# A change to a kernel

A Trainium2 kernel in raw Bass. Each change is traced through the code before it is run; then its result is given, and at the end why.

## The inputs

From the reference program:

~~~python
kernel_name = 'mk_adaln_d4_jaxref_r8_b0ee57'
~~~

The reference program's inputs, by name, type and shape:

~~~text
L0_attn_x: float32 [2, 1024, 128]
L0_attn_in_proj_w: float32 [4, 384, 128]
L0_attn_in_proj_b: float32 [4, 384]
L0_attn_out_proj_w: float32 [4, 128, 128]
L0_attn_out_proj_b: float32 [4, 128]
L0_attn_ffn1_w: float32 [4, 512, 128]
L0_attn_ffn1_b: float32 [4, 512]
L0_attn_ffn2_w: float32 [4, 128, 512]
L0_attn_ffn2_b: float32 [4, 128]
L0_attn_ln1_w: float32 [4, 128]
L0_attn_ln1_b: float32 [4, 128]
L0_attn_ln2_w: float32 [4, 128]
L0_attn_ln2_b: float32 [4, 128]
L0_attn_final_w: float32 [128]
L0_attn_final_b: float32 [128]
L0_ffn_gate_w: float32 [16, 128]
L0_ffn_expert_w: float32 [16, 128, 128]
L0_ffn_expert_b: float32 [16, 128]
L0_c: float32 [2, 128]
L0_wmod: float32 [128, 768]
L1_attn_Wq: float32 [128, 128]
L1_attn_bq: float32 [128]
L1_attn_Wk: float32 [128, 128]
L1_attn_bk: float32 [128]
L1_attn_Wv: float32 [128, 128]
L1_attn_bv: float32 [128]
L1_attn_Wo: float32 [128, 128]
L1_attn_bo: float32 [128]
L1_attn_nrope_freq: float32 [1]
L1_ffn_router_w: float32 [8, 128]
L1_ffn_router_bias: float32 [8]
L1_ffn_sw1: float32 [128, 256]
L1_ffn_sw3: float32 [128, 256]
L1_ffn_sw2: float32 [256, 128]
L1_ffn_ew1: float32 [8, 128, 128]
L1_ffn_ew2: float32 [8, 128, 128]
L1_c: float32 [2, 128]
L1_wmod: float32 [128, 768]
L2_attn_diff: float32 [4, 128, 128]
L2_attn_h_in_proj_w: float32 [512, 128]
L2_attn_h_conv_w: float32 [256, 4]
L2_attn_h_conv_b: float32 [256]
L2_attn_h_x_proj_w: float32 [40, 256]
L2_attn_h_dt_proj_w: float32 [256, 8]
L2_attn_h_dt_proj_b: float32 [256]
L2_attn_h_A_log: float32 [256, 16]
L2_attn_h_D_param: float32 [256]
L2_attn_h_out_proj_w: float32 [128, 256]
L2_attn_d_in_proj_w: float32 [512, 128]
L2_attn_d_conv_w: float32 [256, 4]
L2_attn_d_conv_b: float32 [256]
L2_attn_d_x_proj_w: float32 [40, 256]
L2_attn_d_dt_proj_w: float32 [256, 8]
L2_attn_d_dt_proj_b: float32 [256]
L2_attn_d_A_log: float32 [256, 16]
L2_attn_d_D_param: float32 [256]
L2_attn_d_out_proj_w: float32 [128, 256]
L2_ffn_gate_w: float32 [8, 128]
L2_ffn_gate_b: float32 [8]
L2_ffn_w1: float32 [8, 128, 128]
L2_ffn_b1: float32 [8, 128]
L2_ffn_w2: float32 [8, 128, 128]
L2_ffn_b2: float32 [8, 128]
L2_ffn_w3: float32 [8, 128, 128]
L2_ffn_b3: float32 [8, 128]
L2_c: float32 [2, 128]
L2_wmod: float32 [128, 768]
L3_attn_Wq: float32 [128, 128]
L3_attn_bq: float32 [128]
L3_attn_Wk: float32 [128, 128]
L3_attn_bk: float32 [128]
L3_attn_Wv: float32 [128, 128]
L3_attn_bv: float32 [128]
L3_attn_Wo: float32 [128, 128]
L3_attn_bo: float32 [128]
L3_ffn_router_w1: float32 [128, 128]
L3_ffn_router_w2: float32 [128, 16]
L3_ffn_w1: float32 [16, 128, 256]
L3_ffn_w2: float32 [16, 128, 256]
L3_ffn_w3: float32 [16, 256, 128]
L3_c: float32 [2, 128]
L3_wmod: float32 [128, 768]
~~~

## The kernel

This version passes the check below. Parts that the changes do not touch are left out, as marked.

~~~python
from contextlib import ExitStack, contextmanager
import numpy as np
import concourse.bass as bass
from concourse import mybir
F32 = mybir.dt.float32
BF16 = mybir.dt.bfloat16
U32 = mybir.dt.uint32
ALU = mybir.AluOpType
ACT = mybir.ActivationFunctionType
AX_X = mybir.AxisListType.X
P = 128
B, T = 2, 1024
# ... lines 13 to 291 left out
class Plan:
    S1_NS, DVE_FIX, PV_SWITCH = 0.42, 70, 200
    def __init__(self, layers, ffn, rotate, slots):
# ... lines 295 to 297 left out
        self.NT = len(self.tasks)
        self.kbs = [4 * half + 4 for _, _, half, _ in self.tasks]
        self.slot, self.use = [], []
        seen = [0, 0]
        for _, _, half, _ in self.tasks:
            self.slot.append(seen[half] % slots[half])
            self.use.append(seen[half] // slots[half])
# ... lines 305 to 313 left out
    def lay_first(self):
        self.first = [(tau, *piece) for tau in range(self.NT) for piece in self.pieces(tau)]
        self.task_first, self.task_end, at = [], [], 0
        for tau in range(self.NT):
            self.task_first.append(at)
            at += len(self.pieces(tau))
            self.task_end.append(at)
        cost = [hi - lo + self.DVE_FIX for _, _, _, lo, hi in self.first]
        self.reach = [0]
        for c in cost:
            self.reach.append(self.reach[-1] + c)
        self.group_cost = self.reach[-1] / (self.NT / 2)
# ... lines 326 to 343 left out
    def lay_steps(self):
# ... lines 345 to 395 left out
        def add(task=None, t=None, units=(), first=(0, 0), cost=0.0):
# ... lines 397 to 403 left out
            self.steps.append(dict(task=task, t=t, units=list(units), first=first, side=side, end=now))
        while at[0] < len(items[0]):
            add(cost=0.3)
        steps = [(tau, t) for tau in range(self.NT) for t in range(self.kbs[tau])]
        weight = []
        for tau, t in steps:
            units, width = self.units_of(tau, t)
            weight.append(sum(len(u) * width + self.DVE_FIX for u in units))
        per_group = sum(weight) / (self.NT / 2)
# ... lines 413 to 421 left out
        def due_turns(k):
            nonlocal turned
            out = []
            while turned < self.NT and (k >= self.task_end[turned] + TURN_LAG or k == len(self.first)):
                out.append(("turn", turned))
# ... lines 427 to 434 left out
        done = 0.0
        weighing = True
        for st, (tau, t) in enumerate(steps):
            units, width = self.units_of(tau, t)
            lo, rows = k, []
            for u in units:
                done += (len(u) * width + self.DVE_FIX) / per_group
                k = target(done)
                rows.append(("exp", tau, u, k))
# ... lines 444 to 448 left out
            if t == self.kbs[tau] - 1 and tau % NGRP == NGRP - 1:
# ... lines 450 to 452 left out
        assert k == len(self.first) and turned == self.NT
        self.count()
    def count(self):
# ... lines 456 to 461 left out
        for s, step in enumerate(self.steps):
# ... lines 463 to 473 left out
            if step["task"] is not None:
                self.step_index[(step["task"], step["t"])] = st
                self.step_of[(step["task"], step["t"])] = s
# ... lines 477 to 480 left out
            if step["task"] is not None:
# ... lines 482 to 501 left out
        for tau in range(self.NT):
            total += 4
            self.splits.append(total)
            self.split_at.setdefault(first_step[self.task_end[tau] - 1], []).append(tau)
# ... lines 506 to 518 left out
        for tau in range(self.NT):
            l, b, half, g = self.tasks[tau]
            duty.setdefault(self.turn_step[tau] + 1, []).append((0, "rows", tau))
            saved = self.last_core
            if tau + 1 < self.NT:
                saved = self.step_of[(tau + 1, 1)]
                self.saves.setdefault(saved, []).append(tau)
            duty.setdefault(saved + 1, []).append((1, "out", tau))
            if g == NGRP - 1:
                c = tau // NGRP
                duty.setdefault(later(saved, O_TIMES[0]), []).append((2, "heads", c))
                self.recip_at.setdefault(later(saved, O_TIMES[1]), []).append(c)
                duty.setdefault(later(saved, O_TIMES[2]), []).append((2, "recips", c))
                duty.setdefault(later(saved, O_TIMES[3]), []).append((2, "spread", c))
                self.norm_at.setdefault(later(saved, O_TIMES[4]), []).append(c)
            q = tau // NGRP
            s = max(part_step[("q", q)], part_step[("k", q)]) + 3
            if self.use[tau]:
                self.prior[tau] = latest[(half, self.slot[tau])]
                s = max(s, self.step_of[(self.prior[tau], self.kbs[self.prior[tau]] - 1)] + 1)
            latest[(half, self.slot[tau])] = tau
            s = max(s, earlier(first_step[self.task_first[tau]], STACK_AHEAD))
            duty.setdefault(s, []).append((4, "stack", tau))
        for x, s in part_step.items():
            duty.setdefault(s + 2, []).append((3, "part", x))
        for l in range(1, self.layers):
            s = side_step[("down1", 4 * (l - 1) + 3)] + 1 if l >= 2 else 0
            duty.setdefault(s, []).append((5, "weights", l))
# ... lines 547 to 552 left out
def decoder(nc, M, D, F, W=None):
    SLOTS = F.slots
    plan = Plan(F.layers, F.ffn, F.rotate, SLOTS)
# ... lines 556 to 559 left out
    with ExitStack() as tmp:
# ... lines 561 to 601 left out
        with phase(nc, *names, "cleared", "ones_set", "first_ready", "first_done", "max_split", "s2_ready", "unit_done",
# ... lines 603 to 710 left out
            def _(pe):
# ... lines 712 to 732 left out
                        pe.wait_ge(rows_in[half][s], 48 * (plan.use[tau] + 1))
                    if v >= RING:
                        pe.wait_ge(unit_done, v - RING + 1)
                    a, w, diag = place(tau, t)
                    n = len(heads)
                    bank = M.ps[:, S2_BANK + v % RING, 0:n * w]
                    if n > 1:
                        pe.matmul(bank.rearrange("p (j q) -> p j q", j=n)[:, :, 0:P], M.identb[:],
                                  M.mask_kq[:].unsqueeze(1).to_broadcast([P, n, P]), start=True, stop=False)
                    for x, j in enumerate(heads):
                        for lo in range(0, w, P if n > 1 else w):
                            hi = lo + (P if n > 1 else w)
                            mm = pe.matmul(bank[:, x * w + lo:x * w + hi],
                                           kst[half][0:S2_ROWS, s, t // 4, j, t % 4 * P:(t % 4 + 1) * P],
                                           qst[half][0:S2_ROWS, s, j, a + lo:a + hi], start=n == 1,
                                           stop=x == n - 1 and hi == w and (n > 1 or not diag))
                    if n == 1 and diag:
                        mm = pe.matmul(bank[:, 0:P], M.identb[:], M.mask_kq[:], start=False, stop=True)
                    mm.then_inc(s2_ready, 1)
                def weigh(tau, t):
                    l, b, half, g = tasks[tau]
                    st = plan.step_index[(tau, t)]
                    pe.wait_ge(unit_done, plan.unit_exp_end[(tau, t)] + 1)
                    if t == 0:
                        pe.wait_ge(side_free, plan.v_side[tau // NGRP] + 1)
                        if tau:
                            pe.wait_ge(o_saved, tau)
                        else:
                            pe.wait_ge(cleared, 1)
                            pe.wait_ge(ones_set, 3)
                    a, w, diag = place(tau, t)
                    for j in range(GROUP):
                        mm = pe.matmul(M.ps[32 * j:32 * j + DH + 1, O_BANK, a:CH], v_of(l, b, t)[:, GROUP * g + j, :],
                                       prob[:, st % PROB_STEPS, j, a:CH], start=t == 0, stop=t == plan.kbs[tau] - 1)
                    mm.then_inc(pv_done, 1)
                def side(name, q, n, m):
                    l = q // 4
                    out = M.ps[:, SIDE, :]
                    pe.wait_ge(side_free, m)
                    if name == "proj":
                        pe.wait_ge(o_normed, q - 3)
                        pe.matmul(out, col(l - 1, "wo"), o_all[:, q % 2, :], start=True, stop=True).then_inc(side_ready, 1)
                    elif name == "mean":
                        pe.matmul(out, M.mean[:], z(q), start=True, stop=True).then_inc(side_ready, 1)
                    elif name == "var":
                        pe.wait_ge(squared, n + 1)
                        for blk in range(4):
                            mm = pe.matmul(out[:, blk:blk + 1], sqr[:, n % 2, blk * P:(blk + 1) * P], M.mean[:, 0:1],
                                           start=True, stop=True)
                        mm.then_inc(side_ready, 1)
                    elif name == "bcast":
                        pe.wait_ge(rstd_ready, n + 1)
                        for blk in range(4):
                            mm = pe.matmul(out[:, blk * P:(blk + 1) * P],
                                           rstd[:, n % 2, blk:blk + 1].to_broadcast([P, P]), M.ident[:],
                                           start=True, stop=True)
                        mm.then_inc(side_ready, 1)
                    elif name[:2] == "up":
                        f = int(name[2])
                        pe.wait_ge(normed, n + 1)
                        pe.matmul(out, col(l - 1, "w1")[:, f * P:(f + 1) * P], h_of(n), start=True,
                                  stop=True).then_inc(side_ready, 1)
                    elif name == "down0":
                        pe.wait_ge(gelu_done, q - 3)
                        for f in range(2):
                            pe.matmul(out, col(l - 1, "w2")[:, f * P:(f + 1) * P], hid[:, f, :], start=f == 0, stop=False)
                    elif name == "down1":
                        for f in range(2, 4):
                            mm = pe.matmul(out, col(l - 1, "w2")[:, f * P:(f + 1) * P], hid[:, f, :], start=False,
                                           stop=f == 3)
                        mm.then_inc(side_ready, 1)
                    else:
                        if F.weights_at(l):
                            pe.wait_ge(weights_in, F.weights_at(l))
                        pe.wait_ge(normed, n + 1)
                        if name == "v":
                            for blk in range(4):
                                mm = pe.matmul(out[:, blk * P:(blk + 1) * P], h_of(n)[:, blk * P:(blk + 1) * P],
                                               col(l, "wv"), start=True, stop=True)
                            mm.then_inc(side_ready, 1)
# ... lines 813 to 819 stand in the diff
                    for x, (kind, tau, heads, upto) in enumerate(units):
                        if kind == "turn":
                            turn(step["units_at"] + x, tau)
                        else:
                            second(step["units_at"] + x, tau, step["t"], heads)
                        while k < upto and step["task"] is not None:
                            first(k)
                            k += 1
                        if step["side"] and step["task"] is not None and x == step["side_after"]:
                            side(*step["side"], step["m"])
                    if step["task"] is None and step["side"]:
                        side(*step["side"], step["m"])
                    while k < last:
# ... lines 833 to 843 stand in the diff
                    tau, j, i, lo, hi = plan.first[k]
                    half = tasks[tau][2]
                    at = j * 4 + i - 4 * half
                    w = hi - lo
                    dve.wait_ge(first_ready, k + 1)
                    if k == plan.task_first[tau] and tau >= 3:
                        dve.wait_ge(max_split, plan.splits[tau - 3])
                    if hi < (i + 1) * P:
                        dve.reduce_max(rowmax[:, tau % 3, 0, at:at + 1], M.ps[:, k % RING, 0:w],
                                       AX_X).then_inc(first_done, 1)
                    else:
                        start, seen = -3.0e38, k - 2
                        if lo:
                            start = rowmax[:, tau % 3, 0, at:at + 1]
                            seen = max(seen, plan.piece_at[(tau, j, i, 0)] + 1)
                        if seen > 0:
                            dve.wait_ge(first_done, seen)
                        dve.tensor_tensor_reduce(
                            out=junk[:, k % 3, 0:w], in0=M.ps[:, k % RING, 0:w], in1=M.mask_row[:, T - w:T], scale=1.0,
                            scalar=start, op0=ALU.add, op1=ALU.max,
                            accum_out=rowmax[:, tau % 3, 1, at:at + 1]).then_inc(first_done, 1)
                def side(name, q, n, m):
                    l = q // 4
                    ps = M.ps[:, SIDE, :]
                    dve.wait_ge(side_ready, m + 1)
                    if name == "proj" and F.gain:
                        if q >= 6:
                            dve.wait_ge(x_added, q - 5)
                        dve.tensor_scalar(update[:, q % 2, :], ps, col(l - 1, "bo"), F.gain(q // 2 % 2), ALU.add,
                                          ALU.mult).then_inc(side_free, 1)
                    elif name == "proj":
                        dve.scalar_tensor_tensor(z(q), ps, col(l - 1, "bo"), z(q), ALU.add, ALU.add).then_inc(side_free, 1)
                    elif name == "mean":
                        dve.tensor_tensor(cen(n), z(q), ps, ALU.subtract).then_inc(side_free, 1)
                    elif name == "var":
                        dve.tensor_scalar(var_[:, n % 2, :], ps[:, 0:4], LN_EPS, None, ALU.add).then_inc(side_free, 1)
                    elif name == "bcast":
                        dve.tensor_tensor(sqr[:, n % 2, :], cen(n), ps, ALU.mult).then_inc(side_free, 1)
                    elif name[:2] == "up":
                        f = int(name[2])
                        dve.tensor_scalar(hid[:, f, :], ps, col(l - 1, "b1")[:, f:f + 1], None,
                                          ALU.add).then_inc(side_free, 1)
                    elif name == "down1":
                        dve.scalar_tensor_tensor(z(q), ps, col(l - 1, "b2"), z(q), ALU.add, ALU.add).then_inc(side_free, 1)
                    elif name == "v":
                        v = va[:, l % 2, q // 2 % 2] if q % 2 == 0 else vb[:, q // 2 % 2]
                        dve.tensor_tensor(v[:, :, :, 0:DH], ps.rearrange("p (k h d) -> p k h d", k=4, h=HEADS),
                                          col(l, "bv").rearrange("p (h d) -> p h d", h=HEADS).unsqueeze(1)
                                          .to_broadcast([P, 4, HEADS, DH]), ALU.add).then_inc(side_free, 1)
                    elif name in ("q0", "k0"):
                        if plan.turns_of[(name, q)]:
                            dve.wait_ge(rotated, plan.turns_of[(name, q)])
                        dve.scalar_tensor_tensor(turn_a[:], ps, col(l, "b" + name[0]), F.tables(name[0], q % 2)[0], ALU.add,
                                                 ALU.mult).then_inc(side_free, 1)
                    elif F.rotate:
                        u = plan.part_of[(name, q)]
                        if u >= 2:
                            dve.wait_ge(lo_ready, u - 1)
                        if u:
                            dve.wait_ge(rotated, u)
                        dve.scalar_tensor_tensor(turn_b[:], ps, col(l, "b" + name + "r"), F.tables(name, q % 2)[1], ALU.add,
                                                 ALU.mult).then_inc(side_free, 1)
                        dve.wait_ge(side_free, m + 1)
                        dve.tensor_tensor(full[:, u % 2, :], turn_a[:], turn_b[:], ALU.add).then_inc(rotated, 1)
                    else:
                        u = plan.part_of[(name, q)]
                        if u >= 2:
                            dve.wait_ge(lo_ready, u - 1)
                        dve.tensor_scalar(full[:, u % 2, :], ps, col(l, "b" + name), DH ** -0.5 if name == "q" else 1.0,
                                          ALU.add, ALU.mult).then_inc(side_free, 1)
                def recip(c):
                    dve.wait_ge(o_in[c % 2], 32 * (c // 2 + 1))
                    dve.reciprocal(sums[:, c % 2, :], sums[:, c % 2, :]).then_inc(recip_ready, 1)
                dve.memset(M.ps[:, O_BANK, :], 0.0).then_inc(cleared, 1)
                for s, step in enumerate(steps):
                    k, last = step["first"]
                    while k < step["side_first"]:
                        first(k)
                        k += 1
                    if step["side"] and step["side"][0] != "down0":
# ... lines 924 to 930 left out
            def _(act):
# ... lines 932 to 947 left out
                def save(tau):
                    act.wait_ge(pv_done, plan.step_index[(tau, plan.kbs[tau] - 1)] + 1)
# ... lines 950 to 986 left out
                for s, step in enumerate(steps):
# ... lines 988 to 995 left out
                    if s == plan.last_core:
                        save(plan.NT - 1)
# ... lines 998 to 1483 left out
def attn_l1(nc, M, D):
# ... lines 1485 to 1488 left out
    with ExitStack() as ctx:
# ... lines 1490 to 1544 left out
        with ExitStack() as tmp:
# ... lines 1546 to 1560 left out
            def plan_side():
                order = [("turn", 0), ("turn", 1)]
                for s in range(NS1):
                    if s and s + 1 < NS1:
                        order.append(("turn", s + 1))
# ... lines 1566 to 1570 left out
            with phase(nc, *[f"rows_in{s}" for s in range(NS1)], "s1_ready", "s1_done", "joined", "side_ready", "side_free",
# ... lines 1572 to 1579 left out
                def _(pe):
# ... lines 1581 to 1618 left out
                    def weigh(u):
                        s, kb = divmod(u, QB)
                        b, qh = SETS[s]
                        pe.wait_ge(exp_done, u + 1)
                        if kb == 0 and s:
                            pe.wait_ge(o_copied, s)
                        for h in range(H1):
                            mm = pe.matmul(M.ps[heads[h], O_BANK, :], v[:, b * QB + kb, heads[h]], prob[:, u % PROBS, h, :],
                                           start=kb == 0, stop=kb == QB - 1)
                        mm.then_inc(pv_done, 1)
# ... lines 1629 to 1643 left out
                    for u in range(NS1 * QB):
# ... lines 1645 to 1652 left out
                        if u:
                            weigh(u - 1)
# ... lines 1655 to 1658 left out
                    weigh(NS1 * QB - 1)
# ... lines 1660 to 2124 left out
def moe_l3(nc, M, D, X=None):
    E, F, CAP = 16, 2, 32
# ... lines 2127 to 2130 left out
    with ExitStack() as ctx:
# ... lines 2132 to 2253 left out
        with ExitStack() as tmp:
# ... lines 2255 to 2260 left out
            NT = B * CAP
            GE = CH // (F * NT)
            with phase(nc, "hot_ready", "gathered", "xsel_ready", "gate_ready", "value_ready", "silu_ready",
# ... lines 2264 to 2267 left out
                def _(pe):
# ... lines 2269 to 2274 left out
                    def down(g):
# ... lines 2276 to 2278 left out
                        for k in range(GE):
                            for f in range(F):
                                at = (k * F + f) * NT
                                mm = pe.matmul(M.ps[:, 6 + g % 2, k * NT:(k + 1) * NT], X.down[:, g * GE + k, f, :],
                                               hid[:, g % 2, at:at + NT], start=f == 0, stop=f == F - 1)
                        mm.then_inc(down_ready, 1)
                    for g in range(E // GE):
                        for which, ready in ((0, gate_ready), (1, value_ready)):
                            if g >= 2:
                                pe.wait_ge(silu_ready if which == 0 else hidden_ready, g - 1)
                            for k in range(GE):
                                for f in range(F):
                                    at = (k * F + f) * NT
                                    mm = pe.matmul(M.ps[:, 2 + 2 * which + g % 2, at:at + NT],
# ... lines 2293 to 2310 left out
                def _(dve):
# ... lines 2312 to 2317 left out
                    for g in range(E // GE):
# ... lines 2319 to 2325 left out
                        for b in range(B):
                            es = slice(g * GE * CAP, (g + 1) * GE * CAP)
                            src = M.ps[:, 6 + g % 2, 0:GE * NT].rearrange("p (e b s) -> p b e s", b=B, s=CAP)[:, b]
# ... lines 2329 to 2423 left out
def layout(i):
# ... lines 2425 to 2431 left out
    for l in range(4):
        w, b = i["L0_attn_in_proj_w"][l], i["L0_attn_in_proj_b"][l]
        v = lambda n: i["L0_attn_" + n][l][:, None]
        layers.append(np.concatenate([
# ... lines 2436 to 2503 left out
~~~

## The check

Each version is built for the chip and then run in the instruction-level simulator with its race detector on. The run must end, and the outputs must be finite and agree with the reference within bounds. A version can fail by a data race, a semaphore race, a deadlock, NaN or inf, wrong values, a read of memory that it has not written, or a refusal by the build. The simulator fills memory that was never written with NaN and refuses most reads of bytes that still belong to an earlier tile.

## Change 1, to the kernel above

~~~diff
--- before.py
+++ after.py
@@ -813,7 +813,7 @@
                         else:
                             which = "w" + name[0] + ("r" if F.rotate and name[1:] != "0" else "")
                             pe.matmul(out, col(l, which), h_of(n), start=True, stop=True).then_inc(side_ready, 1)
-                behind = None
+                behind = []
                 for step in steps:
                     k, last = step["first"]
                     units = step["units"]
@@ -833,11 +833,13 @@
                         first(k)
                         k += 1
                     if step["task"] is not None:
-                        if behind:
-                            weigh(*behind)
-                        behind = (step["task"], step["t"])
-                        if behind == (plan.NT - 1, plan.kbs[-1] - 1):
-                            weigh(*behind)
+                        if step["t"] % 2 == 0:
+                            for done in behind:
+                                weigh(*done)
+                            behind = []
+                        behind.append((step["task"], step["t"]))
+                for done in behind:
+                    weigh(*done)
             @block.vector
             def _(dve):
                 def first(k):
~~~

### Trace

1. The diff, hunk by hunk.
- Hunk 1: `behind = None` becomes `behind = []` in the PE block. It is Python bookkeeping for deferred `weigh` calls.
- Hunk 2, inside the loop: the deferred `weigh` calls are now flushed only when `step["t"] % 2 == 0`, and each core step is then appended. This moves matmuls that read `prob[:, st % PROB_STEPS]` and write `O_BANK`, and their waits on `unit_done`, `side_free`, `o_saved`, `cleared` and `ones_set`. It also moves their increments of `pv_done`.
- Hunk 2, special case: `if behind == (plan.NT - 1, plan.kbs[-1] - 1): weigh(*behind)` is removed.
- Hunk 2, after the loop: `for done in behind: weigh(*done)` is placed after every step, those with `task` None included.

2. Which calls are made, and in what order? `kbs` is `4 * half + 4`, so 4 or 8, always even.
- For task 0 with kbs 4, step (0,0) flushes nothing and appends. Step (0,1) appends.
- Step (0,2) flushes (0,0) and (0,1) and appends (0,2). Step (0,3) appends.
- Step (1,0) flushes (0,2) and (0,3).
- In a middle task with kbs 8, step (tau,4) flushes (tau,2) and (tau,3), and step (tau+1,0) flushes (tau,6) and (tau,7).
- For the last task, step (NT-1, kbs-2) flushes the two before it. Steps (NT-1, kbs-2) and (NT-1, kbs-1) stay in the list until the loop over `steps` has ended.

Every core step is weighed once and in the old order. The nth `pv_done` increment therefore still means the nth step, and `step_index + 1` remains the right threshold.

3. How late is each call against the old code? An odd t was weighed after the following step's work and still is: (tau,1) after (tau,2), and (tau,3) after (tau,4) or (tau+1,0). An even t was weighed after (tau,t+1) and is now weighed after (tau,t+2), one step later. The two last steps are the exception. They were weighed within the last core step and now come after all remaining steps.

4. Can the accumulation in `O_BANK` be disturbed? `start=t == 0` comes first and `stop=t == plan.kbs[tau] - 1` last, in unchanged order. The four outputs start at partitions 32*j, which are different quadrants. The Trainium skill's PSUM page says that a starting matmul clears the has_written bits of the bank only over the quadrants it writes, so the four j groups do not clear each other. Firsts, seconds and sides write other banks. This closes.

5. Does `pe.wait_ge(o_saved, tau)` in `weigh(tau, 0)` form a cycle in the middle of the run? It needs `save(tau-1)`, which `plan.saves` places at step (tau,1) on ACT. That save waits `pv_done` for (tau-1, kbs-1), issued by PE at step (tau,0). The waiting `weigh(tau, 0)` is now at (tau,2), later than before, and nothing the save needs stands behind it in the printed lines. This closes.

6. Does the `prob` ring block? The wait of the exp writer on `pv_done` is in the omitted ACT lines, and `PROB_STEPS` and `RING` are not printed. With PROB_STEPS = 2, exp of an even step st would need `weigh(st-2)`, which now stands behind all of `second(st)`. `second` waits `pe.wait_ge(unit_done, v - RING + 1)`, so a step with more than RING units would block itself. With PROB_STEPS = 3, exp of st needs only `weigh(st-3)`, flushed at st-2. The deciding lines are left out, so this stays open and carries no weight.

7. Could the V buffers be overwritten before a delayed weigh reads them? The DVE write of a `v` side waits `side_ready` from a PE matmul. The last readers of a task's V are the (tau, kbs-1) steps, and those are issued where they were before, except for the final task. The delayed even steps still precede the odd ones, so the old last reader remains the bound. For the final task no later layer's V is needed. This closes.

8. What follows the last core step? The question is whether any step there needs the withheld `pv_done`. ACT has `if s == plan.last_core: save(plan.NT - 1)` and keeps iterating `steps`. `save` begins with `act.wait_ge(pv_done, plan.step_index[(tau, plan.kbs[tau] - 1)] + 1)`. For tau = NT-1 that is the total number of core steps. PE reaches this total only with the second call of the loop placed after `steps`.

9. Do steps past `last_core` carry PE work that depends on that save? For tau = NT-1 the plan sets `saved = self.last_core`, then `duty.setdefault(saved + 1, []).append((1, "out", tau))`. Heads, recips, spread and `norm_at` follow at `later(saved, O_TIMES[...])`, so the output handling of the last chunk is laid out beyond the last core step. The PE loop has `if step["task"] is None and step["side"]: side(*step["side"], step["m"])`, which serves sides in such steps.
- The side that consumes a normalised chunk is `proj`, with `pe.wait_ge(o_normed, q - 3)` and weights `col(l - 1, "wo")`, l = q // 4.
- For L layers there are 4L chunks (four per layer, as `4 * (l - 1) + 3` in the plan shows). The last layer's final projection has q = 4L + 3 and waits `o_normed >= 4L`, the norm of the very last chunk.
- That norm needs `o_all` filled from the save of task NT-1. The projection therefore cannot precede `last_core`, and must be a side in a step with task None. The items list that places it is left out, but the dependence leaves no earlier place.

10. The resulting chain: PE, in a trailing step, waits `o_normed >= 4L`. The norm waits for the saved output of task NT-1. `save(NT-1)` waits for the last `pv_done`. The matmul that gives it is queued on PE behind the waiting projection. PE's stream is in order at its waits, so `weigh` cannot overtake. ACT also stands at `save(NT-1)`, so a trailing side waiting for `gelu_done` from later ACT work could stick even sooner. The removed special case issued the last weigh inside the last core step and avoided this cycle.

11. Could a race or bad value come before the stop? Up to `last_core` the order of increments is unchanged, and each moved matmul keeps its own waits: `unit_done` for the exps, `o_saved` for the bank. No new operand or allocation appears, so the build has no new shape or space to refuse.

12. Weighing: the tail cycle holds on every schedule and is the main finding. The ring question of step 6 would also be a hang if it went badly. The remaining doubt is the omitted placement of the trailing sides, which the save, norm and proj dependence all but fixes. The forecast is a deadlock after the last core step.

Verdict before the run: it deadlocks (chance of passing: 4 in 100).

### Result

The version deadlocked.

~~~text
DeadlockException: Deadlock detected!
simulate(): machine quiescent with 23 timeline(s) still parked — deadlock:
  core 0 I-11709: parked on SemWait { wait: SyncWait { sync_type: semaphore, id: 162, ant_name: Some("o_normed"), wait_mode: sem_ge_imm, wait_value: Some(16), wait_reg: None }, receive_overhead_ns: 29 }
  core 0 I-1566: parked on SemWait { wait: SyncWait { sync_type: semaphore, id: 152, ant_name: Some("o_saved"), wait_mode: sem_ge_imm, wait_value: Some(64), wait_reg: None }, receive_overhead_ns: 0 }
  core 0 I-16433: parked on SemWait { wait: SyncWait { sync_type: semaphore, id: 156, ant_name: Some("o_in1"), wait_mode: sem_ge_imm, wait_value: Some(256), wait_reg: None }, receive_overhead_ns: 7 }
[cut]
~~~

## Trying a fix

Step 10 found this cycle. The `o_normed` wait for 16 is `proj`'s `q - 3` at q = 19; `o_saved` 64 is the last task's save, and `o_in1` 256 is `recip(15)`. The list is cut. The final pair must be weighed inside the last core step.

~~~diff
--- before.py
+++ after.py
@@ -839,6 +839,7 @@
                             behind = []
                         behind.append((step["task"], step["t"]))
-                for done in behind:
-                    weigh(*done)
+                        if behind[-1] == (plan.NT - 1, plan.kbs[-1] - 1):
+                            for done in behind:
+                                weigh(*done)
             @block.vector
             def _(dve):
~~~

Both remaining `weigh` calls now precede every trailing projection, so `pv_done` reaches its total and `save(plan.NT - 1)` can run. Pairing stays elsewhere, and each step is still weighed once, in order. The visible waits all belong to the tail, so the `prob` ring likely did not block earlier. A race that the deadlock report hid, in `prob` or the V buffers, is the small remaining risk. Chance of passing: 93 in 100.

The patched version passed the check.

The pass confirms that flushing the last pair inside the last core step cures the cycle (the patched version was not run on a chip). "must be weighed inside the last core step" is too narrow: any place on PE behind the last core step's `second` calls, whose exps the weigh waits for, and ahead of the first wait that needs the last save or ACT work behind it would do. That `o_saved` 64 is the last task's save rests on left-out lines. Pairing is kept everywhere; only the deferral past the loop is given up.

## Why change 1 failed

The rule that decides the case is that a wait blocks what follows it in its engine's stream. The original kernel was protected by `if behind == (plan.NT - 1, plan.kbs[-1] - 1): weigh(*behind)`. The Trainium skill's TensorE page has matmuls start in program order and only weight loads pulled ahead, and its hang page names unsatisfiable waits, so a chip would hang too (not run).

The trace in hindsight. The forecast before the first run was right. Steps 8 to 10 decided it. With L = 4, the 4L of step 9 gives the `o_normed` count in the message. Step 6 is false in "needs only `weigh(st-3)`, flushed at st-2": that holds for even st; for odd st, st-3 is even and is flushed at st-1. Its open question about the `prob` ring is settled in the simulator: the patched version keeps the same delay for every core step before the last two and does not deadlock. Step 9 rested on left-out lines for where the trailing sides stand; the `o_normed` wait bears it out. In step 11, "the order of increments is unchanged" holds among the increments of `pv_done`, but not for all of PE's increments together: that of an even t now comes behind the `s2_ready` increments of the core step two later, which it preceded before.

To carry over. When matmuls are deferred into a list and flushed later, check each flush, the last one included, against the instructions of that engine that precede it: none of them may wait on a result that needs the increments deferred to that flush.
